# A change to a kernel

A Trainium2 kernel in Tile. Each change is traced through the code before it is run; then its result is given, and at the end why.

## The inputs

From the reference program:

~~~python
kernel_name = 'mk_gnn_preln_d1_gnn_r8_da88e5'
~~~

The reference program's inputs, by name, type and shape:

~~~text
x: float32 [12500, 128]
src: int32 [412500]
dst: int32 [412500]
edge_attr_64: float32 [412500, 64]
L0_gnn_Wn: float32 [128, 128]
L0_gnn_bn: float32 [128]
L0_gnn_Wq: float32 [128, 128]
L0_gnn_bq: float32 [128]
L0_gnn_Wk: float32 [128, 128]
L0_gnn_bk: float32 [128]
L0_gnn_Wv: float32 [128, 128]
L0_gnn_bv: float32 [128]
L0_gnn_We: float32 [64, 128]
L0_gnn_be: float32 [128]
L0_gnn_A1: float32 [384, 128]
L0_gnn_b1: float32 [128]
L0_gnn_A2: float32 [128, 8]
L0_gnn_b2: float32 [8]
L0_gnn_gamma: float32 [128]
L0_gnn_beta: float32 [128]
~~~

## The kernel

This version passes the check below. Parts that the changes do not touch are left out, as marked.

~~~python
from contextlib import ExitStack
from itertools import chain
import concourse.bass as bass
import concourse.tile as tile
from concourse import mybir
from concourse.bass import ds, ts
from concourse.masks import make_identity
from concourse._compat import with_exitstack
FP = mybir.dt.float32
BF = mybir.dt.bfloat16
F16 = mybir.dt.float16
I32 = mybir.dt.int32
U8 = mybir.dt.uint8
F8 = mybir.dt.float8e4
AF = mybir.ActivationFunctionType
ALU = mybir.AluOpType
AX = mybir.AxisListType
ET = mybir.EngineType
PSUM = bass.MemoryType.PSUM
DRAM = bass.MemoryType.DRAM
P = 128
D = 128
DE = 64
H = 8
EPS = 1e-5
SLOPE = 0.2
SUPER = 8
WIN = 42
QUAD = 4
UNIT = (2, 3, 4)
RING = 72
RROWS = 20
UNIT_TILES = 12
LANES = 8
QBLOCKS = 12
TABS = 3
OUT = 128
STR = 5
DIG = 10
PIECE = 100
ROW = 2 * D + 1
MARK = 2048.0
MAGIC = float(3 << 22)
NGRP = 4
AHEAD_GRP = 6
NB = 4
FIRST = 1
BEHIND = 3
AHEAD = 140
LEAD = 4
SURE = 3.75
CHUNKS = ((57, 4), (43, 4), (43, 4), (43, 3), (33, 3), (33, 3), (33, 3), (33, 3), (33, 3), (33, 3), (19, 2))
BECAUSE = "worked out within these bounds on the chip"
def _ceil(a, b):
    return -(-a // b)
def interleave(*jobs):
    jobs = [[g, max(n, 1), 0] for g, n in jobs]
    while jobs:
        job = min(jobs, key=lambda j: (j[2] + 0.5) / j[1])
        try:
            next(job[0])
            job[2] += 1
        except StopIteration:
            jobs.remove(job)
def some_steps(job, n):
    for _ in range(n):
        next(job, None)
        yield
class Later:
    def __init__(self):
        self.now = 0
        self.todo = {}
    def after(self, steps, job):
        self.todo.setdefault(self.now + steps, []).append(job)
    def step(self):
        self.now += 1
        for job in self.todo.pop(self.now, []):
            job()
    def rest(self):
        while self.todo:
            self.step()
            yield
@with_exitstack
def kernel_body(ctx: ExitStack, tc: tile.TileContext, n_edges, x, src, dst, ea, w_nv, w_qt, w_kt,
                    w_et, a1, a2, rows, cols, b2, out):
    nc = tc.nc
    NP = x.shape[0]
    NTN = NP // P
    NT = src.shape[1]
    NG = NT // SUPER
    NBIN = DIG * DIG
    assert NTN <= NBIN <= OUT and 2 * 5 * DIG <= NBIN and NG <= 512 and NP >= WIN
    chunks = []
    g0 = 0
    whole = sum(n for n, _ in CHUNKS)
    for i, (n, _) in enumerate(CHUNKS):
        n = NG - g0 if i == len(CHUNKS) - 1 else max(1, round(NG * n / whole))
        chunks.append((g0, n))
        g0 += n
    NC = len(chunks)
    means = [(min((g0 + n) * SUPER * P, n_edges) - g0 * SUPER * P) / NTN for g0, n in chunks]
    tiles_of = []
    for c in reversed(range(NC)):
        mean = sum(means[c:])
        needed = mean + SURE * mean ** 0.5 - P * sum(tiles_of)
        tiles_of.insert(0, max(_ceil(int(needed) + 1, P), CHUNKS[c][1]))
    chunks = [(g0, n, t, NTN * t) for (g0, n), t in zip(chunks, tiles_of)]
    unit_of = [max(u for u in UNIT if u == UNIT[0] or u * t <= UNIT_TILES) for t in tiles_of]
    units_in = [_ceil(NTN, u) for u in unit_of]
    sizes = [max(t for _, _, _, t in chunks[c::TABS]) * P for c in range(TABS)]
    assert all(chunks[c][3] * P == sizes[c] for c in range(TABS)) and all(u in UNIT for u in unit_of)
    base_of = [sum(sizes[:c % TABS]) for c in range(NC)]
    most_cols = max(n for _, n, _, _ in chunks) * SUPER
    spare = sum(sizes)
    assert all((n * SUPER) % (8 * STR) in (0, *range(LANES, 8 * STR)) for _, n, _, _ in chunks)
    from_slot = []
    carried = 0
    for c in range(TABS):
        mean = means[c] + carried
        carried = max(0, mean - tiles_of[c] * P)
        from_slot.append(min(tiles_of[c] * P, 8 * int((mean - SURE * mean ** 0.5) / 8)))
        assert 0 <= tiles_of[c] * P - from_slot[c] <= 2 * P
    room = [from_slot[c] if c < TABS else tiles_of[c] * P for c in range(NC)]
    most_tiles = max(u * t for u, t in zip(unit_of, tiles_of))
    NU = max(units_in)
    def quads_of(ct, nb):
        apart = [(s * ct + a, s * ct + min(a + QUAD, ct)) for s in range(nb) for a in range(0, ct, QUAD)]
        whole = [(a, min(a + QUAD, nb * ct)) for a in range(0, nb * ct, QUAD)]
        return apart if len(apart) == len(whole) else whole
    units = []
    start = 0
    for c, (_, _, ct, _) in enumerate(chunks):
        un = unit_of[c]
        nq = len(quads_of(ct, un))
# ... lines 135 to 144 left out
    const = ctx.enter_context(tc.tile_pool(name="const", bufs=1))
    keep = ctx.enter_context(tc.tile_pool(name="keep", bufs=1))
    dram = ctx.enter_context(tc.tile_pool(name="dram", bufs=1, space=DRAM))
    hn_tab = dram.tile([NP, D], FP, name="hn_tab")
    q_tab = dram.tile([NP, 3 * D], BF, name="q_tab")
    kv_tab = dram.tile([NP, 6 * D], BF, name="kv_tab")
    off_d = dram.tile([NT, P], U8, name="off_d")
    pl_d = dram.tile([4 * most_tiles, P], U8, name="pl_d")
    qrow_d = dram.tile([P, NT], I32, name="qrow_d")
    flag_d = dram.tile([P, NT], FP, name="flag_d")
    tab = dram.tile([spare + 8 * STR * P, ROW], FP, name="tab")
    late = ctx.enter_context(tc.tile_pool(name="late", bufs=1))
# ... lines 157 to 160 left out
    def wait_for(ins, other, reason):
        tc.add_manual_dep(ins, other.name, mybir.DependencyInfo(mybir.DependencyClass.Sync, mybir.DependencyReason.DATA),
                          reason=reason)
    def clear_ends(c):
        size = chunks[c][2] * P
        k = size - from_slot[c]
        for b in range(NTN if k > 0 else 0):
            at = base_of[c] + (b + 1) * size
            i = nc.sync.dma_start(out=tab[at - k:at, :].rearrange("(p j) r -> p (j r)", j=2), in_=blank[0:k // 2, :])
            for other in chain(*sent[:c]):
                tc.declare_no_dep(i.ins, other, reason="edges of the chunks before take no slot that is zeroed")
            ends_of[c].append(i.ins)
            yield
    ident = const.tile([P, P], FP, name="ident")
    make_identity(nc, ident)
    ident_b = const.tile([P, P], BF, name="ident_b")
    nc.vector.tensor_copy(ident_b, ident)
    ones = const.tile([P, P], FP, name="ones")
    nc.vector.memset(ones, 1.0)
    scratch = ExitStack()
    once = scratch.enter_context(tc.tile_pool(name="once", bufs=1))
    first = once.tile([P, P], FP, name="first")
# ... lines 183 to 186 left out
    first_b = const.tile([P, P], F16, name="first_b")
    nc.vector.tensor_copy(first_b, first)
    rest_b = const.tile([P, P], F16, name="rest_b")
    nc.vector.tensor_sub(rest_b, ones, first)
    def iota(name, n, base, step, mult, kind=FP, p=P, pattern=None):
        i = once.tile([p, n], I32, name=name + "_i")
        nc.gpsimd.iota(i, pattern=pattern or [[step, n]], base=base, channel_multiplier=mult)
        f = const.tile([p, n], kind, name=name)
        nc.vector.tensor_copy(f, i)
        return f
    slot_of = [iota(f"slot_of{c}", ct, 0, 1, ct) for c, (_, _, ct, _) in enumerate(chunks)]
    filled = [late.tile([P, NTN], FP, name=f"filled{c}") for c in range(4)]
    carry = [late.tile([P, NTN], FP, name=f"carry{c}") for c in range(2)]
    hole = late.tile([P, 8], FP, name="hole")
    hole_i = late.tile([P, 8], I32, name="hole_i")
    zeros = late.tile([P, ROW], FP, name="zeros")
    nc.vector.memset(zeros, 0.0)
    shift_of = [late.tile([P, 1], FP, name=f"shift_of{c}") for c in range(2)]
    iota_f = iota("iota_f", P, 1, 1, 0)
    bins_f = iota("bins_f", NBIN, 0, 1, 0)
    bins_b = const.tile([P, NBIN, STR], BF, name="bins_b")
# ... lines 208 to 212 left out
    rows_in = const.tile([STR * DIG, DIG], FP, name="rows_in")
# ... lines 214 to 216 left out
    same = const.tile([STR * DIG, STR], FP, name="same")
    first_row = once.tile([STR * DIG, 1], FP, name="first_row")
# ... lines 219 to 221 left out
    third = const.tile([P, 1], FP, name="third")
# ... lines 223 to 227 left out
    a2_sb = const.tile([P, 32], FP, name="a2_sb")
    nc.vector.memset(a2_sb, 0.0)
    nc.scalar.dma_start(out=a2_sb[:, :H], in_=a2)
    b2_all = const.tile([P, H + 1], FP, name="b2_all")
    bend, line = (1.0 - SLOPE) / 2.0, (1.0 + SLOPE) / (1.0 - SLOPE)
# ... lines 233 to 235 left out
    w_ea = const.tile([P, 2, D], FP, name="w_ea")
    pools = [ctx.enter_context(tc.tile_pool(name="count", bufs=2)), ctx.enter_context(tc.tile_pool(name="plan", bufs=1)),
             ctx.enter_context(tc.tile_pool(name="ps_c", bufs=1, space=PSUM))]
    beside = []
    def pools_of(c):
        return beside if c == 1 else pools
    ps_t = ctx.enter_context(tc.tile_pool(name="ps_t", bufs=1, space=PSUM))
    t_bank = ps_t.tile([P, 512], FP, name="t_bank")
    with tc.tile_pool(name="bias_row", bufs=1) as bp:
        b2_row = bp.tile([1, 32], FP, name="b2_row")
# ... lines 246 to 252 left out
    beta3 = const.tile([3, D], BF, name="beta3")
# ... lines 254 to 256 left out
    place1 = keep.tile([P, NT], U8, name="place1")
    block = keep.tile([P, NT], U8, name="block")
    base_i = keep.tile([1, NG], I32, name="base_i")
    trips = keep.tile([1, NC + 1], I32, name="trips")
    left = keep.tile([P, 1], FP, name="left")
    nc.vector.memset(left, 0.0)
    t_end = n_edges // P
    live = keep.tile([P, NT - t_end + 1], FP, name="live")
    slots = {}
    bounds = {}
    def index(c):
        g0, n, _, _ = chunks[c]
        t0, m = g0 * SUPER, n * SUPER
        raw_src, raw_dst = (xp.tile([P, most_cols], I32, name=name)[:, :m] for name in ("raw_src", "raw_dst"))
        nc.sync.dma_start(out=raw_src, in_=src[:, t0:t0 + m])
        nc.sync.dma_start(out=raw_dst, in_=dst[:, t0:t0 + m])
        yield
        whole, f, offset = (xp.tile([P, most_cols + STR], FP, name=name)[:, :m] for name in ("whole", "f", "offset"))
        nc.vector.tensor_scalar(whole, raw_src, 0.5, 1.0 / NTN, op0=ALU.add, op1=ALU.mult)
        nc.vector.tensor_scalar(whole, whole, -0.5, MAGIC, op0=ALU.add, op1=ALU.add)
        yield
        nc.vector.tensor_scalar(place1[:, t0:t0 + m], whole, -MAGIC, 1.0, op0=ALU.add, op1=ALU.add)
        nc.vector.tensor_scalar(whole, whole, -MAGIC, None, op0=ALU.add)
        yield
        nc.vector.scalar_tensor_tensor(f, whole, -float(NTN), raw_src, op0=ALU.mult, op1=ALU.add)
        yield
        head = xp.tile([1, NG], FP, name="head")
        nc.vector.tensor_tensor(head[:, :n], raw_dst[0:1, :].rearrange("p (g k) -> p g k", k=SUPER)[:, :, 0],
                                bounds["all"][:, g0:g0 + n], op=ALU.min)
        nc.vector.tensor_copy(base_i[:, g0:g0 + n], head[:, :n])
        nc.tensor.matmul(t_bank[:, :n], lhsT=ones[0:1, :], rhs=head[:, :n], start=True, stop=True)
        yield
        nc.vector.tensor_sub(offset.rearrange("p (g k) -> p g k", k=SUPER), raw_dst.rearrange("p (g k) -> p g k", k=SUPER),
                             t_bank[:, :n].unsqueeze(2).to_broadcast([P, n, SUPER]))
        yield
        nc.vector.scalar_tensor_tensor(raw_src, f, float(P), whole, op0=ALU.mult, op1=ALU.add)
        inside = xp.tile([P, most_cols + STR], FP, name="whole")[:, :m]
        nc.vector.tensor_scalar(inside, offset, 0.0, None, op0=ALU.is_ge)
        yield
        nc.scalar.dma_start(out=qrow_d[:, t0:t0 + m], in_=raw_src)
        nc.vector.scalar_tensor_tensor(inside, offset, float(WIN), inside, op0=ALU.is_lt, op1=ALU.mult)
        yield
        if t0 + m > t_end:
            at = max(t_end, t0)
            nc.vector.tensor_mul(inside[:, at - t0:], inside[:, at - t0:], live[:, at - t_end:t0 + m - t_end])
        nc.vector.tensor_scalar(inside, inside, -float(OUT), float(OUT), op0=ALU.mult, op1=ALU.add)
        nc.vector.tensor_add(block[:, t0:t0 + m], f, inside)
        yield
        nc.vector.tensor_scalar(offset, offset, -1.0, float(WIN), op0=ALU.max, op1=ALU.min)
        nc.vector.tensor_scalar(offset, offset, 1.0, None, op0=ALU.add)
        yield
        for k, at in enumerate(range(0, m, QUAD * P)):
            w = min(QUAD * P, m - at)
            for j in range(_ceil(w, P)):
                r = min(P, w - j * P)
                nc.tensor.transpose(t_bank[:r, ts(j, P)], offset[:, at + j * P:at + j * P + r], ident)
            yield
            off_t = xp.tile([P, QUAD, P], U8, name=f"off_t{k % 2}")
            j = w // P
            if j > 0:
                nc.scalar.activation(off_t[:, 0:j, :], t_bank[:, 0:j * P].rearrange("p (j e) -> p j e", j=j), AF.Copy)
                nc.scalar.dma_start(out=off_d[t0 + at:t0 + at + j * P, :].rearrange("(j p) e -> p j e", p=P), in_=off_t[:, 0:j, :])
            if w > j * P:
                r = w - j * P
                nc.scalar.activation(off_t[:r, j, :], t_bank[:r, ts(j, P)], AF.Copy)
                nc.scalar.dma_start(out=off_d[t0 + at + j * P:t0 + at + w, :], in_=off_t[:r, j, :])
            yield
    def index_steps(c):
        return 12 + 2 * _ceil(chunks[c][1] * SUPER, QUAD * P)
    def whole_run():
        if t_end < NT:
            e_i = xp.tile([P, NT - t_end], I32, name="e_i")
            nc.gpsimd.iota(e_i, pattern=[[P, NT - t_end]], base=t_end * P, channel_multiplier=1)
            nc.vector.tensor_scalar(live[:, :NT - t_end], e_i, float(n_edges), None, op0=ALU.is_lt)
        bound_i = xp.tile([1, NG], I32, name="bound_i")
        nc.gpsimd.iota(bound_i, pattern=[[AHEAD, NG]], base=FIRST * NB * P - BEHIND * AHEAD - WIN, channel_multiplier=0)
        bounds["all"] = xp.tile([1, NG], FP, name="bound")
        nc.vector.tensor_scalar(bounds["all"], bound_i, float(NP - WIN), None, op0=ALU.min)
# ... lines 335 to 337 left out
    def count(c):
        g0, n, _, _ = chunks[c]
        cp, ip, ps_c = pools_of(c)
        hist = ps_c.tile([P, 512], FP, name="run")
# ... lines 342 to 346 left out
        for p0 in range(first_tile, last_tile, piece):
            w = min(piece, last_tile - p0)
            deep = ip.tile([P, piece if c == 0 else NBIN * STR // 2], FP, name="f" if c == 0 else "deep")
# ... lines 350 to 352 left out
            hi = cp.tile([P, piece], BF, name="hi")
# ... lines 354 to 356 left out
            lo = ip.tile([P, piece], BF, name="lo")
# ... lines 358 to 361 left out
            for t0 in range(0, w, wide):
                groups = _ceil(min(wide, w - t0), STR)
                if c == 0:
                    both = [xp.tile([P, wide * DIG], F16, name=f"one{i}_{t0 // wide % 2}") for i in range(2)]
                else:
                    one = cp.tile([P, NBIN, STR], F16, name="one").rearrange("p a b -> p (a b)")
# ... lines 368 to 382 left out
        below[c] = so = pools_of(c)[1].tile([STR * DIG, STR + 1, DIG], FP, name="below")
# ... lines 384 to 389 left out
    def plan(c):
        ct = chunks[c][2]
        _, ip, ps_c = pools_of(c)
        bank = ps_c.tile([P, 512], FP, name="run")
        tens = ip.tile([P, NBIN * STR // 2], FP, name="deep")[:STR * DIG, 0:NBIN]
# ... lines 395 to 399 left out
        least = ip.tile([P, 2], FP, name="least")
# ... lines 401 to 418 left out
        some = values(trips[0:1, c:c + 1], ET.Pool, 1)[0]
# ... lines 420 to 432 left out
    def values(row, engine, high):
        return nc.values_load_multi_w_load_instructions(
            row, engines=[engine], min_val=0, max_val=high, skip_runtime_bounds_check_because=BECAUSE)[1]
    def place_slots(c):
        g0, n, ct, tiles = chunks[c]
# ... lines 438 to 440 left out
        slots[c] = [late.tile([P, batch], I32, name=f"slots{c % 2}_{k}") for k in range(_ceil(nt, batch))]
        flags = {}
        first_none = max(0, t_end - g0 * SUPER)
        run = ps_c.tile([P, 512], FP, name="run")
        strips = run[:, :STR * NBIN].rearrange("p (b s) -> p b s", s=STR)
        half = DIG // 2
        for a in range(0, DIG, half):
            tens = ip.tile([P, NBIN * STR // 2], FP, name="deep")[:STR * DIG, :]
# ... lines 449 to 460 left out
        def select(t0):
            m = min(STR, nt - t0)
            if t0 % batch == 0:
                w = min(batch, nt - t0)
                near[:] = [cp.tile([P, batch], BF, name="near")]
                nc.vector.tensor_copy(near[0][:, :w], block[:, g0 * SUPER + t0:g0 * SUPER + t0 + w])
            one = cp.tile([P, NBIN, STR], F16, name="one")
            nc.vector.tensor_tensor(
                one[:, :, :m], bins_b[:, :, :m],
                near[0][:, t0 % batch:t0 % batch + m].unsqueeze(1).to_broadcast([P, NBIN, m]), op=ALU.is_equal)
            ones_of[t0] = one[:, :, :m]
        def add(t0, matrix):
            o = ones_of[t0]
            nc.tensor.matmul(strips[:, :, :o.shape[2]], lhsT=matrix, rhs=o, start=False, stop=False, skip_group_check=True)
        to_put = []
        def put_flags():
            for t0, t1, rank in to_put:
                nc.sync.dma_start(out=flag_d[:, g0 * SUPER + t0:g0 * SUPER + t1], in_=rank[:, :t1 - t0])
            to_put.clear()
        def settle(t0, t1):
# ... lines 481 to 485 left out
            rank = cp.tile([P, 8 * STR], FP, name="rank")
# ... lines 487 to 489 left out
            to = cp.tile([P, 8 * STR], FP, name="to")
            if c < NC - 1:
                nxt = chunks[c + 1][2] * P
                far = cp.tile([P, 8 * STR], FP, name="far")
# ... lines 494 to 506 left out
            some = cp.tile([P, 1], FP, name="some")
# ... lines 508 to 511 left out
        for t0 in range(0, nt, STR):
# ... lines 513 to 518 left out
            if t0 == done:
                flags[t0] = cp.tile([P, batch], FP, name="num")
            if t0 + STR < nt:
                select(t0 + STR)
            num = flags[done][:, t0 - done:t0 - done + m]
            nc.vector.tensor_reduce(num, strips[:, :NTN, :m].rearrange("p b m -> p m b"), AX.X, ALU.max)
            if t0 + m - done == batch or t0 + m == nt:
                settle(done, t0 + m)
            yield
        put_flags()
    def ready(c):
        yield from count(c)
        yield from plan(c)
        yield from place_slots(c)
    def ready_steps(c):
        nt = chunks[c][1] * SUPER
        return _ceil(nt, (8 if c == 0 else 5) * STR) + 4 + 2 * _ceil(nt, STR)
    def ready_planned():
        return _ceil(chunks[0][1] * SUPER, 8 * STR) + 3
    def ready_enough():
        return ready_steps(0) - 2 * _ceil(chunks[0][1] * SUPER, STR) + 2 * 8 + 1
    def nodes():
        xts, hns, partss, rests, tpos, hTs, means, sqs, rs, mp = {}, {}, {}, {}, {}, {}, {}, {}, {}, {}
        size = {b: min(NB, NTN - b * NB) for b in range(_ceil(NTN, NB))}
        def load(b):
            n = size[b]
            xts[b] = np_.tile([P, NB, D], FP, name="xt")
            nc.sync.dma_start(out=xts[b][:, :n, :], in_=x_c[:, b * NB:b * NB + n, :])
        def centre(b):
            n, y = size[b], xts[b][:, :size[b], :]
            mean = np_.tile([P, NB], FP, name="mean_n")
            nc.vector.tensor_reduce(mean[:, :n], y, AX.X, ALU.add)
            nc.vector.tensor_scalar(mean[:, :n], mean[:, :n], 1.0 / D, None, op0=ALU.mult)
            nc.vector.tensor_sub(y, y, mean[:, :n].unsqueeze(2).to_broadcast([P, n, D]))
        def square(b):
            n = size[b]
            sqs[b] = np_.tile([P, NB, D], FP, name="sq_n")
            nc.scalar.activation(sqs[b][:, :n, :], xts[b][:, :n, :], AF.Square)
        def spread(b):
            n = size[b]
            var = np_.tile([P, NB], FP, name="var_n")
            nc.vector.tensor_reduce(var[:, :n], sqs.pop(b)[:, :n, :], AX.X, ALU.add)
            rs[b] = np_.tile([P, NB], FP, name="rstd_n")
            nc.vector.tensor_scalar(rs[b][:, :n], var[:, :n], 1.0 / D, EPS, op0=ALU.mult, op1=ALU.add)
        def root(b):
            nc.scalar.activation(rs[b][:, :size[b]], rs[b][:, :size[b]], AF.Sqrt)
        def scale(b):
            n, y = size[b], xts[b][:, :size[b], :]
            r = rs.pop(b)
            nc.vector.reciprocal(r[:, :n], r[:, :n])
            nc.vector.tensor_mul(y, y, r[:, :n].unsqueeze(2).to_broadcast([P, n, D]))
        def turn(b):
            tpos[b] = tps.tile([P, NB, P], FP, name="tp")
            xt = xts.pop(b)
            for j in range(size[b]):
                nc.tensor.transpose(tpos[b][:, j, :], xt[:, j, :], ident)
        def relu(b):
            n = size[b]
            hTs[b] = np_.tile([P, NB, P], FP, name="hT")
            nc.scalar.activation(hTs[b][:, :n, :], tpos.pop(b)[:, :n, :], AF.Relu)
            hns[b] = np_.tile([P, NB, D], FP, name="hn")
            partss[b] = np_.tile([P, NB, 3, 3 * D], BF, name="parts")
        def project(b, j):
            mp[b, j] = mps.tile([P, 4, D], FP, name="mp")
            flat = mp[b, j].rearrange("p a d -> p (a d)")
            nc.tensor.matmul(flat, lhsT=hTs[b][:, j, :], rhs=w_all.rearrange("p a d -> p (a d)"), start=True, stop=False,
                             skip_group_check=True)
            nc.tensor.matmul(flat, lhsT=once3, rhs=bias3, start=False, stop=True, skip_group_check=True)
        def keep_h(b, j):
            nc.vector.tensor_copy(hns[b][:, j, :], mp[b, j][:, 0, :])
        def upper(b, j):
            nc.scalar.activation(partss[b][:, j, 0, :], mp[b, j][:, 1:4, :].rearrange("p a d -> p (a d)"), AF.Copy)
        def lower(b, j):
            rests[b, j] = rest = np_.tile([P, 3 * D], FP, name="rest")
            nc.vector.tensor_sub(rest, mp.pop((b, j))[:, 1:4, :].rearrange("p a d -> p (a d)"), partss[b][:, j, 0, :])
        def middle(b, j):
            nc.scalar.activation(partss[b][:, j, 1, :], rests[b, j], AF.Copy)
        def lowest(b, j):
            nc.vector.tensor_sub(partss[b][:, j, 2, :], rests.pop((b, j)), partss[b][:, j, 1, :])
        def store(b):
            t0, n = b * NB, size[b]
            parts = partss.pop(b)[:, :n]
            for s in range(3):
                i = nc.sync.dma_start(out=kv_c[:, t0:t0 + n, ts(s, 2 * D)], in_=parts[:, :, s, D:])
                for other in win_loads:
                    tc.declare_no_dep(i.ins, other, reason="windows before lie in nodes that were done by then")
            nc.scalar.dma_start(out=hn_c[:, t0:t0 + n, :], in_=hns.pop(b)[:, :n, :])
            for s in range(3):
                nc.scalar.dma_start(out=q_c[:, t0:t0 + n, ts(s, D)], in_=parts[:, :, s, 0:D])
            stored[0] += n
        when = {}
        def at(t, order, job, *args):
            when.setdefault(t, []).append((order, len(when.get(t, ())), job, args))
        for b in size:
            t = 28 * b
            at(t - 52, 9, load, b)
            for k, job in enumerate((centre, square, spread, root, scale)):
                at(t - 16 + 2 * k, 8, job, b)
            at(t - 5, 0, turn, b)
            at(t - 3, 0, relu, b)
            for j in range(size[b]):
# ... lines 620 to 622 left out
                at(u + 4, 5, keep_h, b, j)
                at(u + 5, 5, lower, b, j)
                at(u + 7, 4, middle, b, j)
                at(u + 9, 5, lowest, b, j)
            at(t + 35, 7, store, b)
        for t in range(min(when), max(when) + 1):
            for _, _, job, args in sorted(when.get(t, []), key=lambda j: j[:2]):
                job(*args)
            yield
    stored = [0]
    node_at = [0, 28 * _ceil(NTN, NB) + 35 - 2 * LEAD]
    acc = ctx.enter_context(tc.tile_pool(name="acc", bufs=1)).tile([P, NTN, D], FP, name="acc")
    most = late.tile([P, 1], FP, name="most")
    sums = late.tile([P, 1], FP, name="sums")
    less_of = [late.tile([P, NU], FP, name=f"less_of{c}") for c in range(2)]
    nothing = late.tile([P, 1], FP, name="nothing")
    nc.vector.memset(nothing, 1e30)
    sums_of = [late.tile([P, NU], FP, name=f"sums_of{c}") for c in range(2)]
    def sum_chunk(c, most_in):
        last = units_in[c] - 1
        less = less_of[c % 2][:, 0:last + 1]
        most_in = most_in[:, 0:last + 1]
        nc.scalar.activation(most_in, less, AF.Exp, bias=less[:, last:last + 1], scale=-1.0)
        if c > 0:
            fade = late.tile([P, 1], FP, name="fade_sums")
            old = units_in[c - 1] - 1
            nc.scalar.activation(fade, less_of[1 - c % 2][:, old:old + 1], AF.Exp, bias=less[:, last:last + 1], scale=-1.0)
        mine = sums_of[c % 2][:, 0:last + 1]
        nc.vector.tensor_mul(mine, mine, most_in)
        part = late.tile([P, 1], FP, name="part_sums")
# ... lines 653 to 655 left out
    def newest(top_of, old, new, pool):
        top = pool.tile([P, 1], FP, name="top")
        nc.vector.tensor_reduce(top, top_of, AX.X, ALU.max)
        nc.tensor.transpose(t_bank[0:1, 0:P], top, ident)
        top1 = pool.tile([1, 1], FP, name="top1")
        nc.vector.tensor_reduce(top1, t_bank[0:1, 0:P], AX.X, ALU.max)
        nc.tensor.matmul(t_bank[:, 0:1], lhsT=ones[0:1, :], rhs=top1, start=True, stop=True)
        shift = pool.tile([P, 2], FP, name="shift")
# ... lines 664 to 666 left out
        fade = pool.tile([P, 1], FP, name="fade")
        nc.scalar.activation(fade, shift[:, 1:2], AF.Exp, bias=shift[:, 0:1], scale=1.0)
        return fade, shift[:, 0:1]
    rring = ctx.enter_context(tc.tile_pool(name="pr", bufs=1)).tile([P, RROWS, ROW], FP, name="row")
    main = ctx.enter_context(ExitStack())
    p2 = main.enter_context(tc.tile_pool(name="p2", bufs=3))
    p1 = main.enter_context(tc.tile_pool(name="p1", bufs=2))
    ps_row = main.enter_context(tc.tile_pool(name="ps_row", bufs=2, space=PSUM))
    xp = setup.enter_context(tc.tile_pool(name="index", bufs=1))
    indexing = index(0)
    next(indexing)
    whole_run()
    np_ = setup.enter_context(tc.tile_pool(name="nodes", bufs=2))
    node_steps = nodes()
    for _ in range(15):
        next(node_steps)
    weights = setup.enter_context(tc.tile_pool(name="weights", bufs=1))
    blank = weights.tile([P, 2 * ROW], FP, name="blank")
    nc.vector.memset(blank, 0.0)
    w_all = weights.tile([P, 4, D], FP, name="w_all")
    bias_all = weights.tile([P, 4, D], FP, name="bias_all")
    bias3 = weights.tile([3, 4 * D], BF, name="bias3")
    once3 = weights.tile([3, P], BF, name="once3")
    nc.vector.memset(once3, 1.0)
    with tc.tile_pool(name="prep", bufs=1) as prep, tc.tile_pool(name="prep_ps", bufs=1, space=PSUM) as pps:
        row_bc = prep.tile([P, 3, D], FP, name="row_bc")
# ... lines 693 to 696 left out
        a1_sb = prep.tile([P, 3, D], FP, name="a1_sb")
        nc.sync.dma_start(out=a1_sb, in_=a1.rearrange("(s p) d -> p s d", p=P))
        wt = prep.tile([P, 3, D], FP, name="wt")
        for i, w in enumerate((w_qt, w_kt, w_et)):
            nc.sync.dma_start(out=wt[:, i, :], in_=w)
        col = prep.tile([P, 3], FP, name="col")
        nc.sync.dma_start(out=col, in_=cols)
        fold = pps.tile([P, 4, D], FP, name="fold")
# ... lines 705 to 709 left out
        colb = prep.tile([P, 3, P], FP, name="colb")
        for i in range(3):
            nc.vector.tensor_copy(colb[:, i, :], col[:, i:i + 1].to_broadcast([P, P]))
        bias_ps = pps.tile([P, D], FP, name="bias_ps")
# ... lines 714 to 719 left out
        mean = prep.tile([P, 4], FP, name="mean_w")
# ... lines 721 to 725 left out
        beta = prep.tile([1, D], FP, name="beta")
        beta_parts = prep.tile([1, 3, D], BF, name="beta_parts")
        nc.scalar.dma_start(out=beta, in_=rows[4:5, :])
        bias_parts = prep.tile([1, 3, 4 * D], BF, name="bias_parts")
# ... lines 730 to 740 left out
    tps = setup.enter_context(tc.tile_pool(name="t_ps", bufs=1, space=PSUM))
    mps = setup.enter_context(tc.tile_pool(name="m_ps", bufs=2, space=PSUM))
    beside += [setup.enter_context(tc.tile_pool(name="count1", bufs=2)), setup.enter_context(tc.tile_pool(name="plan1", bufs=1)),
               setup.enter_context(tc.tile_pool(name="ps_c1", bufs=1, space=PSUM))]
    def nodes_for(g):
        while stored[0] * P < min(NP, FIRST * NB * P + AHEAD * (g - BEHIND)):
            next(node_steps)
    def first_nodes():
        while stored[0] < FIRST * NB and next(node_steps, 0) is None:
            yield
    first_ready = ready(0)
    for _ in indexing:
# ... lines 753 to 757 left out
    def scatter(c, g, k, row):
        g0 = chunks[c][0]
        m = min(P, n_edges - (g * SUPER + k) * P)
        if m > 0:
# ... lines 762 to 772 left out
            if t == 0:
# ... lines 774 to 776 left out
                for other in ends_of[c] if c < TABS else ():
                    wait_for(i.ins, other, "zeros are written before edges")
            sent[c].append(i.ins)
    halves = SUPER // 2
    loaded = [-1]
    taken = [0]
    def next_bank(c):
        taken[0] += 1
        if c > 0 and taken[0] % 3 == 0:
            return t_bank
        return ps_row.tile([P, 512], FP, name="row_ps")
    def first_stage():
# ... lines 789 to 793 left out
        def load(g):
# ... lines 795 to 797 left out
            ea_g = p2.tile([P, halves * P], FP, name="ea_t")
# ... lines 799 to 801 left out
            kv = p2.tile([3 * WIN, 2 * D], BF, name="kv")
# ... lines 803 to 805 left out
            offs = p2.tile([3 * WIN, SUPER * P], U8, name="offs")
# ... lines 807 to 809 left out
        def select(g):
            ea_g, kv, offs = got[g]
            sel = p1.tile([3 * WIN, SUPER * P], F8, name="sel")
            for k in range(2):
                part = ts(k, halves * P)
                nc.vector.tensor_scalar(sel[:, part], offs[:, part], third[:3 * WIN, :], None, op0=ALU.is_equal, saturate=False)
            got[g] = ea_g, kv, sel
        def evict(g, k, bank):
            at = (g * halves + k) * 2 % RROWS
            row = rring[:, at:at + 2, :]
            if k % 2 == 0:
                nc.scalar.activation(rring[:, at:at + 4, 0:1].rearrange("p (k b) r -> p k (b r)", b=2),
                                     place1[:, g * SUPER:(g + 1) * SUPER].rearrange("p (b k) -> p k b", b=2)[:, k:k + 2, :],
                                     AF.Copy)
            nc.scalar.activation(row[:, :, 1:ROW], bank, AF.Copy)
            for b in range(2):
                scatter(chunk_of[g], g, b * halves + k, row[:, b, :])
# ... lines 827 to 849 left out
    def second_stage():
        rows_of, qws, plss, state = {}, {}, {}, {}
        held = pb.tile([P, RING, ROW], FP, name="rows_of")
        held_q = pb.tile([P, QBLOCKS, 3 * D], BF, name="qw")
        state["s_ps"] = ps_s.tile([P, 512], FP, name="s_ps")
        nc.vector.memset(state["s_ps"], 0.0)
        def load(i):
# ... lines 857 to 866 left out
            for other in chain(sent[c][-2 * LANES:], holes_of[c][-2 * LANES:]):
                wait_for(got.ins, other, "a block's edges are in the table before it is read")
            loads_of[c].append(got.ins)
        def load_q(i):
            b, nb = units[i]["b"], units[i]["nb"]
            qws[i] = held_q[:, q_place[i]:q_place[i] + nb, :]
            nc.sync.dma_start(out=qws[i], in_=q_tab.rearrange("(p t) d -> p t d", p=P)[:, b:b + nb, :])
        def places(i):
            n = units[i]["n"]
            state["turned", i] = bank = next_bank(units[i]["c"] + 1)
            nc.tensor.transpose(bank[:n, 0:P], rows_of[i][:, 0:n, 0:1].rearrange("p j r -> p (j r)"), ident)
        def put_places(i):
            n = units[i]["n"]
            plT = p3.tile([most_tiles, P], U8, name=f"plT{i % 2}")
            nc.scalar.activation(plT[:n, :], state.pop(("turned", i))[:n, 0:P], AF.Copy)
            at = i % 4 * most_tiles
            queue = nc.sync if units[i]["c"] == NC - 1 else nc.scalar
            queue.dma_start(out=pl_d[at:at + n, :], in_=plT[:n, :])
        def spread_places(i):
            n = units[i]["n"]
            plss[i] = p1.tile([P, most_tiles * P], U8, name="pls")
            at = i % 4 * most_tiles
            nc.sync.dma_start(out=plss[i][:, 0:n * P], in_=pl_d[at:at + n, :].rearrange("t e -> (t e)").unsqueeze(0)
                              .to_broadcast([P, n * P]))
        def select(i):
            n = units[i]["n"] * P
            size = QUAD * P if units[i]["c"] < NC - 1 else n
            sel = p1.tile([P, most_tiles * P], F8, name="sel_q")
            for a in range(0, n, size):
                b = min(a + size, n)
                nc.vector.tensor_scalar(sel[:, a:b], plss[i][:, a:b], part1, None, op0=ALU.is_equal, saturate=False)
            plss[i] = sel
        def turn(i, q):
            a, b = units[i]["quads"][q]
            ct = units[i]["ct"]
            h_ps = ps_h.tile([P, QUAD * P], FP, name="h_ps")
# ... lines 903 to 911 left out
        def steep(i, q):
            a, b = units[i]["quads"][q]
            m = b - a
            h_ps = state.pop((i, q))[:, 0:m * P]
            low = p3.tile([P, QUAD * P], FP, name="low")[:, 0:m * P]
            nc.scalar.activation(low, h_ps, AF.Copy, scale=SLOPE)
            nc.vector.tensor_max(rows_of[i][:, a:b, 1:D + 1],
                                 h_ps.rearrange("p (j e) -> p j e", j=m), low.rearrange("p (j e) -> p j e", j=m))
        def heads_of(i):
            n = units[i]["n"]
            for r in range(4):
                nc.tensor.matmul(state["s_ps"][32 * r:32 * (r + 1), 0:n * 32].rearrange("p (t e) -> p t e", t=n), lhsT=a2_sb,
                                 rhs=rows_of[i][:, 0:n, 1 + 32 * r:1 + 32 * (r + 1)], start=True, stop=True,
                                 skip_group_check=True)
        def by_slot(i):
            n = 32 * units[i]["n"]
            state["zt"] = p3.tile([P, most_tiles * 32], FP, name="zt")
            nc.vector.transpose(state["zt"][:, 0:n], state["s_ps"][:, 0:n])
        def scores(i):
            w = units[i]
            c, b, nb, ct, n = w["c"], w["b"], w["nb"], w["ct"], w["n"]
            none = ps.tile([P, most_tiles], FP, name="none")[:, 0:n]
            nc.vector.tensor_tensor(none.rearrange("p (u j) -> p u j", u=nb), slot_of[c].unsqueeze(1).to_broadcast([P, nb, ct]),
                                    filled[c % 4][:, b:b + nb].unsqueeze(2).to_broadcast([P, nb, ct]), op=ALU.is_ge)
            summed = ps.tile([P, most_tiles], FP, name="summed")[:, 0:n]
# ... lines 937 to 940 left out
            state["score", i] = score = ps.tile([P, most_tiles], FP, name="score")
            state["top"] = ps.tile([P, 1], FP, name="top_of")
            nc.vector.tensor_tensor_reduce(score[:, 0:n], summed, none, 1.0, -3e38, op0=ALU.add, op1=ALU.max,
                                           accum_out=state["top"])
        def spread_top(i):
            nc.tensor.matmul(state["s_ps"][:, 0:P], lhsT=state["top"].to_broadcast([P, P]), rhs=ident, is_transpose=True,
                             start=True, stop=True, skip_group_check=True)
        def before(i):
            return less_of[units[i - 1]["c"] % 2][:, units[i - 1]["u"]:units[i - 1]["u"] + 1] if i > 0 else nothing
        def greatest(i):
            c, u = units[i]["c"], units[i]["u"]
            nc.vector.tensor_scalar(state["s_ps"][:, 0:P], state["s_ps"][:, 0:P], -1.0, before(i), op0=ALU.mult, op1=ALU.min,
                                    accum_out=less_of[c % 2][:, u:u + 1])
        def pieces(i):
            w = units[i]
            old = unit_of[w["c"] - 1]
            return w["b"] // old, (w["b"] + w["nb"] - 1) // old - w["b"] // old + 1
        def exponentials(i):
            c, u, n = units[i]["c"], units[i]["u"], units[i]["n"]
            score = state["score", i][:, 0:n]
            less = less_of[c % 2][:, u:u + 1]
            nc.scalar.activation(score, score, AF.Exp, bias=less, accum_out=sums_of[c % 2][:, u:u + 1])
            if c > 0:
                u0, k = pieces(i)
                state["fade", i] = ps.tile([P, UNIT[-1]], FP, name="fade_of")
                nc.scalar.activation(state["fade", i][:, 0:k], less_of[1 - c % 2][:, u0:u0 + k], AF.Exp, bias=less, scale=-1.0)
        def add_weights(c):
            sum_chunk(c, p3.tile([P, NU], FP, name="most_in"))
        def weights(i, q):
            state["w", i, q] = ws = []
            a, b = units[i]["quads"][q]
            for t in range(a, b):
                w = pw.tile([P, P], FP, name="w")
                ws.append(w)
                if units[i]["c"] == NC - 1 and t == b - 1:
                    state["peak", i, q] = w, t
                    continue
                nc.vector.tensor_scalar(w, iota_f, rows_of[i][:, t, 0:1], state["score", i][:, t:t + 1],
                                        op0=ALU.is_equal, op1=ALU.mult)
        def peaks(i, q):
            w, t = state.pop(("peak", i, q))
            nc.scalar.activation(w, iota_f, AF.Abs, bias=rows_of[i][:, t, 0:1], scale=-1.0)
            nc.scalar.activation(w, w, AF.Relu, bias=state["score", i][:, t:t + 1], scale=-4.0)
        def products(i, q):
            ct = units[i]["ct"]
            if q == 0:
                state["o_ps"] = ps_o.tile([P, 512], FP, name="o_ps")
            for t, w in enumerate(state.pop(("w", i, q)), units[i]["quads"][q][0]):
                nc.tensor.matmul(state["o_ps"][:, ts(t // ct, D)], lhsT=w, rhs=rows_of[i][:, t, D + 1:ROW], start=t == 0,
                                 stop=t % ct == ct - 1, skip_group_check=True)
# ... lines 991 to 1005 left out
        plan_of = {}
        def at(when, turn_, job, *args):
            plan_of.setdefault(when, []).append((turn_, len(plan_of[when]) if when in plan_of else 0, job, args))
        for i, w in enumerate(units):
# ... lines 1010 to 1042 left out
    def ring(size, length, done):
        place, owner, free = [], [None] * size, []
        for i, w in enumerate(units):
            at = place[-1] + length(units[i - 1]) if i else 0
            if at + length(w) > size:
                at = 0
            place.append(at)
            free.append(max((done(units[j]) for j in owner[at:at + length(w)] if j is not None), default=None))
            owner[at:at + length(w)] = [i] * length(w)
        return place, free
# ... lines 1053 to 1060 left out
    def load_at(i):
        return load_times[i]
    def all_sums():
        nu, un = units_in[NC - 1], unit_of[NC - 1]
        most_in = late.tile([P, NU], FP, name="most_in")
        most_of = late.tile([P, nu, un], FP, name="most_of")
        nc.vector.tensor_scalar(most, less_of[(NC - 1) % 2][:, nu - 1:nu], -1.0, None, op0=ALU.mult)
        sum_chunk(NC - 1, most_in)
        nc.vector.tensor_copy(most_of, most_in[:, 0:nu].unsqueeze(2).to_broadcast([P, nu, un]))
        return most_of.rearrange("p u b -> p (u b)")[:, 0:NTN]
    def count_left():
        nc.tensor.matmul(t_bank[:, 0:1], lhsT=ones, rhs=left, start=True, stop=True)
        nc.vector.tensor_scalar(trips[:, NC:NC + 1], t_bank[0:1, 0:1], 0.0, None, op0=ALU.is_gt)
    flag_of = []
    def any_left():
        flag_of.append(nc.values_load(trips[0:1, NC:NC + 1], min_val=0, max_val=1, skip_runtime_bounds_check_because=BECAUSE))
        yield
    def other_edges(most_of):
        with tc.tile_pool(name="others", bufs=1) as op, tc.tile_pool(name="others_ps", bufs=1, space=PSUM) as ops_:
            for arm in tc.Switch(flag_of[0], 2):
                if arm == 0:
                    continue
                with tc.For_i(0, NG, 1) as g:
                    b2_bc = op.tile([P, H], FP, name="b2_bc")
                    nc.sync.dma_start(out=b2_bc, in_=b2.to_broadcast([P, H]))
                    nc.vector.tensor_scalar(b2_bc, b2_bc, bend / H, None, op0=ALU.mult)
                    ea_t = op.tile([P, halves * P], FP, name="ea_t")
                    nc.sync.dma_start(out=ea_t, in_=ea.rearrange("g p f -> p g f")[:, ds(g, 1), :].rearrange("p a f -> p (a f)"))
                    to = op.tile([P, SUPER], I32, name="to_n")
                    nc.sync.dma_start(out=to, in_=dst[:, ds(g * SUPER, SUPER)])
                    qrow = op.tile([P, SUPER], I32, name="qrow_n")
                    nc.sync.dma_start(out=qrow, in_=qrow_d[:, ds(g * SUPER, SUPER)])
                    flag = op.tile([P, SUPER], FP, name="flag")
                    nc.sync.dma_start(out=flag, in_=flag_d[:, ds(g * SUPER, SUPER)])
                    qf = op.tile([P, SUPER], FP, name="qf")
                    nc.vector.tensor_copy(qf, qrow)
                    blk = op.tile([P, SUPER], FP, name="blk")
# ... lines 1098 to 1101 left out
                    pl = op.tile([P, SUPER], FP, name="pl")
                    nc.vector.scalar_tensor_tensor(pl, blk, -float(P), qf, op0=ALU.mult, op1=ALU.add)
                    row_f = op.tile([P, SUPER], FP, name="row_f")
# ... lines 1105 to 1107 left out
                    z = op.tile([P, SUPER, H], FP, name="z_n")
                    v = op.tile([P, SUPER, D], FP, name="v_n")
                    for k in range(SUPER):
                        kv = op.tile([P, 6 * D], BF, name="kv_n")
                        nc.gpsimd.indirect_dma_start(out=kv, out_offset=None, in_=kv_tab[:, :],
                                                     in_offset=bass.IndirectOffsetOnAxis(ap=to[:, k:k + 1], axis=0))
                        qr = op.tile([P, 3 * D], BF, name="qr")
                        nc.gpsimd.indirect_dma_start(out=qr, out_offset=None, in_=q_tab[:, :],
                                                     in_offset=bass.IndirectOffsetOnAxis(ap=qrow[:, k:k + 1], axis=0))
                        whole = op.tile([P, 2 * D], FP, name="whole_n")
# ... lines 1118 to 1124 left out
                        bank = ops_.tile([P, 512], FP, name="bank")
# ... lines 1126 to 1128 left out
                        low = op.tile([P, D], FP, name="low_n")
                        nc.vector.tensor_scalar(low, hid, SLOPE, None, op0=ALU.mult)
                        nc.vector.tensor_max(hid, hid, low)
                        bank = ops_.tile([P, 512], FP, name="bank")
                        nc.tensor.transpose(bank[:, 0:P], hid, ident)
                        hT = op.tile([P, P], FP, name="hT_n")
                        nc.vector.tensor_copy(hT, bank[:, 0:P])
                        bank = ops_.tile([P, 512], FP, name="bank")
# ... lines 1137 to 1139 left out
                    sc = op.tile([P, SUPER], FP, name="sc")
                    nc.vector.tensor_reduce(sc, z, AX.X, ALU.add)
                    nc.vector.tensor_scalar(sc, sc, 1.0 / bend, None, op0=ALU.mult)
                    none = op.tile([P, SUPER], FP, name="none_n")
                    nc.vector.tensor_scalar(none, flag, 1e30, -1e30, op0=ALU.mult, op1=ALU.add)
                    nc.vector.tensor_add(sc, sc, none)
                    fade, shift = newest(sc, most, most, op)
                    nc.scalar.activation(sc, sc, AF.Exp, bias=shift, scale=1.0)
                    part = op.tile([P, 1], FP, name="part_n")
                    nc.vector.tensor_reduce(part, sc, AX.X, ALU.add)
                    nc.vector.scalar_tensor_tensor(sums, sums, fade, part, op0=ALU.mult, op1=ALU.add)
                    nc.vector.tensor_scalar(most_of, most_of, fade, None, op0=ALU.mult)
                    nc.vector.tensor_mul(acc, acc, most_of.unsqueeze(2).to_broadcast([P, NTN, D]))
                    nc.vector.memset(most_of, 1.0)
                    nc.vector.tensor_mul(v, v, sc.unsqueeze(2).to_broadcast([P, SUPER, D]))
                    with tc.For_i(0, NTN, 1) as b:
                        here = op.tile([P, SUPER], FP, name="here")
                        nc.vector.tensor_tensor(here, blk, bins_f[:, ds(b, 1)].to_broadcast([P, SUPER]), op=ALU.is_equal)
                        bank = ops_.tile([P, 512], FP, name="bank")
                        for k in range(SUPER):
                            w = op.tile([P, P], FP, name="w_n")
# ... lines 1161 to 1164 left out
    x_v, hn_v, out_v = (v.rearrange("(p t) d -> p t d", p=P) for v in (x, hn_tab, out))
    groups = [(t0, min(NGRP, NTN - t0)) for t0 in range(0, NTN, NGRP)]
    tiles = []
    spare_rows = rring.rearrange("p j r -> p (j r)")
    early = RROWS * ROW // (2 * NGRP * D)
    def fetch(k, pair):
        t0, n = groups[k]
        tiles.append(pair)
        xt, hn = pair
        nc.sync.dma_start(out=hn, in_=hn_v[:, t0:t0 + n, :])
        nc.sync.dma_start(out=xt, in_=x_v[:, t0:t0 + n, :])
    def fetch_early():
        for k in range(early):
            at = 2 * NGRP * D * k
            fetch(k, [spare_rows[:, at + i * NGRP * D:at + (i + 1) * NGRP * D].rearrange("p (t d) -> p t d", t=NGRP)
                      for i in range(2)])
            yield
    second = second_stage()
    ends = [load_at(first_unit[c]) - LEAD for c in range(NC)]
    ends.append(2 * (units[-1]["start"] + units[-1]["nq"]) + units[-1]["lag"])
    first = first_stage()
    for c in range(NC + 1):
        jobs = []
        if c == NC:
            count_left()
# ... lines 1190 to 1192 left out
        if c < NC:
            jobs.append((some_steps(first, chunks[c][1] * halves + (c == NC - 1)), chunks[c][1] * halves))
        if c > 0:
            n = ends[c] - ends[c - 1]
            idle = LEAD if c == 1 else 0
            if c == NC:
                jobs.append((fetch_early(), early + 2))
            jobs.append((chain(some_steps(second, n - 8), any_left(), some_steps(second, 8)) if c == NC else
                         chain(iter([None] * idle), some_steps(second, n - idle)), n))
        if c == 0:
            jobs.append((first_ready, (ready_steps(0) - ready_enough()) * 6 // 5))
            jobs.append((chain(index(1), ready(1), *(index(k) for k in range(2, NC))),
                         ready_steps(1) + sum(index_steps(k) for k in range(1, NC))))
        elif c + 1 < NC:
            jobs.append((ready(c + 1), ready_steps(c + 1)))
        if c == 0:
            jobs.append((chain(*(clear_ends(k) for k in range(1, TABS))), (TABS - 1) * NTN))
        if c == 0:
            with tc.manual_schedule(engines={ET.PE, ET.DVE, ET.Activation, ET.SP}):
                interleave(*jobs)
                for _ in node_steps:
                    pass
            setup.close()
            pb = main.enter_context(tc.tile_pool(name="pb", bufs=1))
            ps = main.enter_context(tc.tile_pool(name="ps", bufs=5))
            pq = main.enter_context(tc.tile_pool(name="pq", bufs=4))
            pw = main.enter_context(tc.tile_pool(name="pw", bufs=8))
            p3 = main.enter_context(tc.tile_pool(name="p3", bufs=1))
            ps_h = main.enter_context(tc.tile_pool(name="ps_h", bufs=2, space=PSUM))
            ps_s = main.enter_context(tc.tile_pool(name="ps_s", bufs=1, space=PSUM))
            ps_o = main.enter_context(tc.tile_pool(name="ps_o", bufs=1, space=PSUM))
        else:
            with tc.manual_schedule(engines={ET.PE, ET.DVE, ET.Activation, ET.SP}):
                interleave(*jobs)
        if c < TABS:
            clear_holes(c)
    assert next(second, None) is None
    main.close()
    with tc.tile_pool(name="last", bufs=1, reuse_waits="tile") as lp:
        gamma = lp.tile([P, D], FP, name="gamma")
        ones3 = lp.tile([3, P], BF, name="ones3")
        nc.vector.memset(ones3, 1.0)
        def fetch_late(k):
            fetch(k, [lp.tile([P, NGRP, D], FP, name=f"{v}{k}")[:, :groups[k][1], :] for v in ("xt", "hn")])
# ... lines 1237 to 1245 left out
        rinv = lp.tile([P, 1], FP, name="rinv")
        nc.vector.reciprocal(rinv, t_bank[:, 0:1])
        nc.vector.tensor_scalar(part_of, part_of, rinv, None, op0=ALU.mult)
        var = lp.tile([P, NTN], FP, name="var")
        with tc.tile_pool(name="out_ps", bufs=5, space=PSUM) as ops_:
            for k, ((t0, n), (xt, hn)) in enumerate(zip(groups, tiles)):
# ... lines 1252 to 1255 left out
                bank = ops_.tile([P, NGRP, D], FP, name="out_ps")[:, :n, :]
# ... lines 1257 to 1270 left out
                nc.tensor.matmul(flat, lhsT=ident, rhs=y.rearrange("p t d -> p (t d)"), start=False, stop=True,
                                 skip_group_check=True)
                nc.scalar.activation(xt, bank, AF.Copy)
                nc.sync.dma_start(out=out_v[:, t0:t0 + n, :], in_=xt)
def kernel(x, src, dst, edge_attr_64, **weights):
# ... lines 1276 to 1283 left out
    def columns(v):
        return np.ascontiguousarray(np.pad(v, (0, edges - e)).reshape(edges // P, P).T)
# ... lines 1286 to 1302 left out
    ins = [nc.dram_tensor(f"in_{k}", a.shape, mybir.dt.from_np(a.dtype), kind="ExternalInput").ap()
           for k, a in arrays.items()]
    out = nc.dram_tensor("out", (nodes, D), FP, kind="ExternalOutput").ap()
# ... lines 1306 to 1310 left out
~~~

## The check

Each version is built for the chip and then run in the instruction-level simulator with its race detector on. The run must end, and the outputs must be finite and agree with the reference within bounds. A version can fail by a data race, a semaphore race, a deadlock, NaN or inf, wrong values, a read of memory that it has not written, or a refusal by the build. The simulator fills memory that was never written with NaN and refuses most reads of bytes that still belong to an earlier tile. Tile gives a tile its slot at its first write; tiles of one tag take their slots in the order in which the code first writes them, while other ready work may be reordered; a deadlock over slots is found when the kernel is built.

## Change 1, to the kernel above

~~~diff
--- before.py
+++ after.py
@@ -585,7 +585,7 @@
                              skip_group_check=True)
             nc.tensor.matmul(flat, lhsT=once3, rhs=bias3, start=False, stop=True, skip_group_check=True)
         def keep_h(b, j):
-            nc.vector.tensor_copy(hns[b][:, j, :], mp[b, j][:, 0, :])
+            nc.scalar.activation(hns[b][:, j, :], mp[b, j][:, 0, :], AF.Copy)
         def upper(b, j):
             nc.scalar.activation(partss[b][:, j, 0, :], mp[b, j][:, 1:4, :].rearrange("p a d -> p (a d)"), AF.Copy)
         def lower(b, j):
@@ -612,25 +612,25 @@
         for b in size:
             t = 28 * b
             at(t - 52, 9, load, b)
-            for k, job in enumerate((centre, square, spread, root, scale)):
-                at(t - 16 + 2 * k, 8, job, b)
+            for before, job in ((20, centre), (18, square), (15, spread), (11, root), (8, scale)):
+                at(t - before, 8, job, b)
             at(t - 5, 0, turn, b)
             at(t - 3, 0, relu, b)
             for j in range(size[b]):
                 u = t + 7 * j
                 at(u, 3, project, b, j)
                 at(u + 3, 4, upper, b, j)
-                at(u + 4, 5, keep_h, b, j)
-                at(u + 5, 5, lower, b, j)
-                at(u + 7, 4, middle, b, j)
-                at(u + 9, 5, lowest, b, j)
-            at(t + 35, 7, store, b)
+                at(u + 4, 4, keep_h, b, j)
+                at(u + 6, 5, lower, b, j)
+                at(u + 10, 4, middle, b, j)
+                at(u + 13, 5, lowest, b, j)
+            at(t + 36, 7, store, b)
         for t in range(min(when), max(when) + 1):
             for _, _, job, args in sorted(when.get(t, []), key=lambda j: j[:2]):
                 job(*args)
             yield
     stored = [0]
-    node_at = [0, 28 * _ceil(NTN, NB) + 35 - 2 * LEAD]
+    node_at = [0, 28 * _ceil(NTN, NB) + 36 - 2 * LEAD]
     acc = ctx.enter_context(tc.tile_pool(name="acc", bufs=1)).tile([P, NTN, D], FP, name="acc")
     most = late.tile([P, 1], FP, name="most")
     sums = late.tile([P, 1], FP, name="sums")
@@ -1201,8 +1201,8 @@
                          chain(iter([None] * idle), some_steps(second, n - idle)), n))
         if c == 0:
             jobs.append((first_ready, (ready_steps(0) - ready_enough()) * 6 // 5))
-            jobs.append((chain(index(1), ready(1), *(index(k) for k in range(2, NC))),
-                         ready_steps(1) + sum(index_steps(k) for k in range(1, NC))))
+            jobs.append((chain(index(1), ready(1)), index_steps(1) + ready_steps(1)))
+            jobs.append((chain(*(index(k) for k in range(2, NC))), sum(index_steps(k) for k in range(2, NC))))
         elif c + 1 < NC:
             jobs.append((ready(c + 1), ready_steps(c + 1)))
         if c == 0:
~~~

### Trace

1. The hunks in order.
 - `keep_h`: the copy of `mp[b, j][:, 0, :]` into `hns[b]` moves from VectorE to ScalarE. It touches PSUM tag "mp" (bufs=2) and SBUF tag "hn".
 - The `nodes` timetable: centre, square, spread, root and scale move to t-20, -18, -15, -11 and -8. keep_h gets order 4, lower moves to u+6, middle to u+10, lowest to u+13 and store to t+36. Tags: xt, mean_n, sq_n, var_n, rstd_n, rest, parts, hn, mp.
 - `node_at`: 35 becomes 36.
 - The job list for c == 0: one chain `index(1), ready(1), index(2..)` becomes two jobs, `index(1), ready(1)` and `index(2..NC-1)`. Both are given to `interleave`. This touches every tag of pool `xp` (bufs=1) and the shared `t_bank`.

2. keep_h. The ScalarE source is PSUM fp32 and the destination is SBUF fp32, both legal for that engine. `upper` also reads the same bank on ScalarE, and `lower` reads it on VectorE two steps later. Both engines read one bank, but Tile orders same-bank pairs of two engines. `lower` does `mp.pop((b, j))` at u+6, while keep_h indexes `mp[b, j]` at u+4, so no KeyError arises.

3. The node timetable by hand, with 28 steps per block.
 - "mp" for j is written at u, and j+2 takes the same slot at u+14. The last reader is now at u+6, so the slot is free in code order.
 - "rest" for j is born at u+6 and last read by `lowest` at u+13. For j+1 it is born at u+13, and j+2, which reuses the slot, at u+20, after u+13.
 - For j=3, `lowest` falls at t+21+13 = t+34, before the store at t+36.
 - "parts" and "hn" of block b+2 are born at or after t+56-3 = t+53, after t+36.
 - "xt" of b+2 is loaded at t+56-52 = t+4, and its slot's last reader `turn(b)` is at t-5.
 - scale at t-8 precedes turn at t-5. spread at t-15 follows square at t-18, and root at t-11 precedes scale.
 
 The first 15 steps cover t = -52 to -38, which holds only load(0), as before. The loop name `before` is local to `nodes`. Nothing here inverts a slot order.

4. node_at is a list entry moved by one step. Its consumer is in left-out lines (first_stage is partly left out). The printed `nodes_for` advances on `stored[0]`, which is counted at the store itself, so the printed part stays consistent.

5. The job split. Do the two jobs really overlap inside `index`? `interleave` takes the job with the least `(j[2] + 0.5) / j[1]`. With NG near the sum of CHUNKS, 403, chunk 1 has 43 groups and 344 columns. index_steps(1) = 12 + 2*ceil(344/512) = 14. ready_steps(1) = ceil(344/40) + 4 + 2*ceil(344/5) = 9 + 4 + 138 = 151. Job A therefore has weight 165. Job B covers chunks 2 to 10, nine of them at 14 steps, weight 126.
 - A, step 1: 0.5/165 = 0.0030
 - B, step 1: 0.5/126 = 0.0040
 - A, step 2: 1.5/165 = 0.0091
 - B, step 2: 1.5/126 = 0.0119
 - A, step 3: 0.0152; B, step 3: 0.0198; A, step 4: 0.0212
 
 A needs about a dozen steps to finish index(1), so B runs through most of index(2) alongside it. Moderate changes in NG do not alter this, since the two weights stay comparable.

6. What do the overlapping generators share? Each calls `xp.tile([P, most_cols], I32, name=name)` for "raw_src" and "raw_dst", then "whole", "f", "offset" and "head". The names carry no chunk number, and `xp` is opened with `tc.tile_pool(name="index", bufs=1)`. There is one slot per tag.
 - A1 writes raw_src(1) and raw_dst(1) by `nc.sync.dma_start`.
 - B1 issues the loads of raw_src(2) and raw_dst(2) on the same SP queue. Their first write needs the slots of raw_src(1) and raw_dst(1), which are released only after all accessors of those tiles.
 - The accessors of raw_src(1) still to come: A2's `tensor_scalar(whole, raw_src, ...)`, A4's `scalar_tensor_tensor(f, ...)`, the later `scalar_tensor_tensor(raw_src, f, float(P), whole, ...)`, and `nc.scalar.dma_start(out=qrow_d..., in_=raw_src)`.

7. Could this merely delay B? The loop runs under `tc.manual_schedule(engines={ET.PE, ET.DVE, ET.Activation, ET.SP})`, so the order on DVE is the code's. DVE sequence: A2 (writes whole(1) from raw_src(1)), B2 (writes whole(2) from raw_src(2)), A3, B3, A4 and so on.
 - B2 needs the load of raw_src(2), which needs the release of raw_src(1), which needs A4 and the later `scalar_tensor_tensor(raw_src, ...)`.
 - Those stand behind B2 on the in-order DVE queue.
 
 That closes a cycle: B2 waits for a DVE instruction behind B2. A second cycle exists without the DMA: whole(2) is first written in B2 on the slot of whole(1), while A3 still has to read whole(1) for `place1`. The scheduler cannot move A3 or A4 ahead, because the engine's order is fixed.

8. Was the old order free of this? The old chain finished index(1) and then ready(1) before index(2) made its first tile. index(0) runs separately through `for _ in indexing:` before the interleaved jobs, with its lines partly left out. The one reuse within an index, `inside` under name "whole", comes after the last read of `whole`, so it does not circle.

9. `t_bank`. This is one tile of a bufs=1 pool, so it gives no slot wait. A's `nc.tensor.matmul(t_bank[:, :n], ... rhs=head ...)` is followed by a yield and then by the subtraction that reads `t_bank[:, :n]`. B's head matmul or offset transposes could land between them in code order and replace the values. From the keys, A's head matmul is about step 5 (4.5/165 = 0.0273) and the subtraction is step 6 (0.0333). B, step 4 is at 0.0278, which is the `f` step, so the head matmuls miss each other here. B's transposes could still meet uses of the bank in ready(1), if its left-out lines hold any. This would be a value fault, met only after a build that succeeds.

10. Weighing. The node changes trace clean. The job split puts two live users on single-slot tags, in an order fixed per engine, so the slot cycle on raw_src, raw_dst and whole exists on every schedule. It is met when the build allocates slots, before any wrong value from `t_bank` could show. The forecast is a deadlock reported at build time.

Verdict before the run: it deadlocks (chance of passing: 3 in 100).

### Result

The version deadlocked.

~~~text
DeadlockException: Deadlock detected!
Tile raw_src_853 (needed by I-855, InstDMACopy from kernel.py::271) is waiting for a slot of tag 'raw_src' (without tag= or offset=, a tile's tag is its name) of pool 'index' (bufs=1); all of that tag's slots are held by raw_src_849.
If the tiles on a line above must be live at the same time, raise bufs= for their tag or give some of them another tag.
  line 1306, in kernel: with tile.TileContext(nc) as tc:
~~~

## Trying a fix

Steps 6 and 7 of the trace already found this fault: `raw_src_853`, needed by the load I-855, is the tile of `index(2)`, while `raw_src_849`, which holds the only slot of tag 'raw_src' of pool 'index' (bufs=1), is that of `index(1)`. A repair must finish `index(1)` first, then run `ready(1)` beside the later indexes.

~~~diff
--- before.py
+++ after.py
@@ -54,5 +54,5 @@
 def _ceil(a, b):
     return -(-a // b)
-def interleave(*jobs):
+def woven(*jobs):
     jobs = [[g, max(n, 1), 0] for g, n in jobs]
     while jobs:
@@ -63,4 +63,9 @@
         except StopIteration:
             jobs.remove(job)
+        else:
+            yield
+def interleave(*jobs):
+    for _ in woven(*jobs):
+        pass
 def some_steps(job, n):
     for _ in range(n):
@@ -1202,6 +1207,7 @@
         if c == 0:
             jobs.append((first_ready, (ready_steps(0) - ready_enough()) * 6 // 5))
-            jobs.append((chain(index(1), ready(1)), index_steps(1) + ready_steps(1)))
-            jobs.append((chain(*(index(k) for k in range(2, NC))), sum(index_steps(k) for k in range(2, NC))))
+            later_steps = sum(index_steps(k) for k in range(2, NC))
+            side = woven((ready(1), ready_steps(1)), (chain(*(index(k) for k in range(2, NC))), later_steps))
+            jobs.append((chain(index(1), side), index_steps(1) + ready_steps(1) + later_steps))
         elif c + 1 < NC:
             jobs.append((ready(c + 1), ready_steps(c + 1)))
~~~

Only one `index` generator is live at a time, so its single-slot tags circle no more, and `ready(1)` draws from the pools in `beside`. The job's weight is that of the old chain, and no space is added. The risk is `t_bank`: a left-out line of `ready(1)` could use it between an index's write and read. Later `ready(c + 1)` jobs already run beside users of `t_bank`, so that is unlikely. The new node timetable is otherwise untested. Chance of passing: 84 in 100.

The patched version passed the check.

The run confirms that `index(1)` ahead of `woven` cures the slot deadlock and keeps `ready(1)` beside the later indexes; it gives up only `index(1)` beside `index(2)`. "A repair must finish `index(1)` first" is too strong: the message names more bufs or other tags, though `t_bank` would stay shared. The forecast on `t_bank` guessed at left-out lines. The node hunks were not tested alone, and the patched version was not run on a chip.

## Why change 1 failed

The rule comes from the message and the stated slot behaviour: a tag at bufs=1 holds one live tile, and the next first write waits for every use of the holder. With the engine order fixed by `manual_schedule`, those uses must not stand behind an instruction that needs the new tile. Before the change, the single chain `index(1), ready(1), index(2)...` protected the slots.

On a chip. The build stops while the instructions are being ordered, so no program exists and nothing reaches a chip.

The trace in hindsight. The verdict before the run was right, for the right cause: steps 6 and 7 decided it.
Step 5 is false in "ready_steps(1) = ceil(344/40) + 4 + 2*ceil(344/5) = 9 + 4 + 138 = 151" and "weight 165". For c = 1 the divisor is 5 * STR = 25, so the terms are 14 + 4 + 138 = 156, and the weight is 170. Step 9 inherits it: "4.5/165 = 0.0273" is 4.5/170 = 0.0265, and its 0.0333 is 0.0324. Step 5's own keys for A become 0.0029, 0.0088, 0.0147 and 0.0206. The step order is unchanged.
Step 10 is too broad in naming raw_dst. The last reader of raw_dst(1) is A's step 6, at 0.0324, and the first reader of raw_dst(2) is B's step 5, at 0.0357. On the printed DVE order that tag closes no cycle of its own; raw_src and whole do.
Step 1 is too broad in "This touches every tag of pool `xp`": the tags e_i and bound_i are made in `whole_run`, and the `one{i}_...` tags only in `count` for c = 0, so the split does not touch them.
Step 9's doubt, transposes of later indexes in `t_bank` beside `ready(1)`, rests on left-out lines. The patched version keeps that overlap and passed the check. It also keeps the `keep_h` and timetable changes that steps 2 to 4 cleared.

To carry over. When one chained generator job is split into two interleaved ones under a fixed engine order, list the tags in which both create tiles, and count the tiles live at once against bufs. Where a new tile must wait for a slot, check that no remaining use of the tile that holds it stands behind an instruction that waits, directly or through others, for the new tile.
